# A change to a kernel

A Trainium2 kernel in raw Bass. Each change is traced through the code before it is run; then its result is given, and at the end why.

## The inputs

From the reference program:

~~~python
kernel_name = 'mk_conv_preact_d4_conv_nhwc768_r4_536b5c'
~~~

The reference program's inputs, by name, type and shape:

~~~text
x: float32 [1, 16, 16, 192]
L0_conv_qkv_w: float32 [192, 576]
L0_conv_qkv_b: float32 [576]
L0_conv_proj_w: float32 [192, 192]
L0_conv_proj_b: float32 [192]
L0_conv_rel_pos_h: float32 [31, 16]
L0_conv_rel_pos_w: float32 [31, 16]
L1_conv_wq: float32 [192, 192]
L1_conv_bq: float32 [192]
L1_conv_wk: float32 [192, 192]
L1_conv_bk: float32 [192]
L1_conv_wv: float32 [192, 192]
L1_conv_bv: float32 [192]
L1_conv_wo: float32 [192, 192]
L1_conv_bo: float32 [192]
L1_conv_attn_biases: float32 [12, 2]
L1_conv_ln1_g: float32 [192]
L1_conv_ln1_b: float32 [192]
L1_conv_ln3_g: float32 [192]
L1_conv_ln3_b: float32 [192]
L1_conv_w1: float32 [192, 768]
L1_conv_b1: float32 [768]
L1_conv_w2: float32 [768, 192]
L1_conv_b2: float32 [192]
L2_conv_registers: float32 [16, 192]
L2_conv_qkv_w: float32 [576, 192]
L2_conv_qkv_b: float32 [576]
L2_conv_out_w: float32 [192, 192]
L2_conv_out_b: float32 [192]
L3_conv_qkv_w: float32 [576, 192]
L3_conv_qkv_b: float32 [576]
L3_conv_proj_w: float32 [192, 192]
L3_conv_proj_b: float32 [192]
L3_conv_rel_pos_h: float32 [63, 16]
L3_conv_rel_pos_w: float32 [63, 16]
~~~

## The kernel

This version passes the check below. Parts that the changes do not touch are left out, as marked.

~~~python
from contextlib import ExitStack
import numpy as np
import concourse.bass as bass
from concourse import mybir
from concourse.alu_op_type import AluOpType as ALU
ACT = mybir.ActivationFunctionType
AX = mybir.AxisListType
F32 = mybir.dt.float32
F32R = mybir.dt.float32r
BF16 = mybir.dt.bfloat16
SIDE = 16
T = SIDE * SIDE
C = 192
CC = 96
NC = C // CC
HD = 16
NH = C // HD
HPC = CC // HD
P = 128
# ... lines 20 to 26 stand in the diff
COPY_OF = {h: c for c, heads in enumerate(COPIES) for h in heads}
REG_SLOTS = (2, 6, 10)
REL_PARTS = ((0, 0, slice(0, NG)), (0, 1, slice(0, NG)), (1, 0, slice(0, NG)), (1, 1, slice(0, 1)), (1, 1, slice(1, NG)))
AFTER_MAXIMA = (8, 9)
COPIED_AFTER = {1: 2, 2: 3, 4: 4, 6: 5, 7: 6}
NREG = 16
FF = 768
FM = FF // P
KEY0 = NREG
REG1 = KEY0 + T
KW = REG1 + 32
REACH = (SIDE // 2 + 3) * SIDE
WINDOW = NREG + REACH
GN_GROUP = C // 32
# ... lines 41 to 45 left out
LAYERS = 4
REL_LAYERS = (0, 3)
TURNED = HD // 2 * HPC
KEYS_AT = 64
PACKED = KEYS_AT + TURNED
Q2 = NG * P
BLOCKS = 7
FREE = P - BLOCKS * HD
Q_HIGH, Q_LOW, Q_AGAIN, ROW_HIGH, COL_HIGH, ROW_LOW, COL_LOW = range(BLOCKS)
# ... lines 55 to 59 left out
def build(nc, a, out):
    with ExitStack() as ctx:
        def sb(name, shape, dt=F32):
            return ctx.enter_context(nc.sbuf_tensor(name, shape, dt))
        def key_column(l):
            return Q2 if l in REL_LAYERS else C
        def rows_of(stack, block, first=0, last=T):
            return stack[FREE + block:P:BLOCKS, :, first:last]
        def ps(name, shape):
            return ctx.enter_context(nc.psum_tensor(name, shape, F32))
        X = sb("X", [CC, NC, T])
        XN = sb("XN", [CC, NC, T])
        FL = sb("FL", [CC, NC, T])
# ... lines 73 to 79 stand in the diff
        QF = sb("QF", [CC, NC, T])
        KF = sb("KF", [CC, NC, T])
        QH = sb("QH", [CC, NC, T], F32R)
        QL = sb("QL", [CC, NC, T], F32R)
        KH = sb("KH", [CC, NC, T], F32R)
        KL = sb("KL", [CC, NC, T], F32R)
        QHL = sb("QHL", [P, NG, T], F32R)
        RF = {part: sb(f"RF{part}", [TURNED, NC, T]) for part in "qk"}
        RH = sb("RH", [P, NG, T], F32R)
        RL = sb("RL", [P, NG, T], F32R)
        QS = [sb(f"QS{i}", [P, NH, T], F32R) for i in range(2)]
        KS = sb("KS", [P, NH, KW], F32R)
        VX = sb("VX", [P, 2, NH, 32])
# ... lines 93 to 95 left out
        NM = sb("NM", [P, len(TURNS), 2, 32], F32R)
# ... lines 97 to 102 left out
        GM = sb("GM", [CC, NC, 2])
        GT = sb("GT", [CC, 6, NC])
# ... lines 105 to 111 stand in the diff
        VECS = sb("VECS", [PACKED, 2 * len(VEC)])
        QBIAS = sb("QBIAS", [P, len(REL_LAYERS), NG])
        RELT = sb("RELT", [P, 4, GH * 32])
# ... lines 115 to 120 left out
        PCOL = sb("PCOL", [P, 3])
        ABT = sb("ABT", [P, 2, NH])
        ABH = sb("ABH", [P, 2, NH], F32R)
        ABL = sb("ABL", [P, 2, NH])
        ABS = sb("ABS", [P, 3, NH])
        REGT = sb("REGT", [CC, NC, P])
# ... lines 127 to 129 left out
        VRB = sb("VRB", [P, C])
# ... lines 131 to 133 left out
        RINGS = [[ps(f"RING{r}{i}", [P, 512]) for i in range(2)] for r in range(2)]
        PA = ps("PA", [P, 512])
        PB = ps("PB", [P, 512])
        PC = [ps(f"PC{i}", [P, 512]) for i in range(2)]
# ... lines 138 to 168 left out
        def rel_psum(l, w, b):
            terms = rel_bank(l, w, b)[0:64, 0:NG * P]
            if w == 0:
# ... lines 172 to 183 stand in the diff
            return (PC[0] if i else PA)[0:PACKED, T:2 * T]
        def rel_part(tile, w, b):
# ... lines 186 to 195 left out
        def turn_bank(t):
            return PC[1] if t in (1, 3) else PA
        def exponents(l, h):
            return RINGS[0][h % 2] if h in AFTER_MAXIMA else slot("e", l, h)
# ... lines 200 to 208 stand in the diff
        names += ["ident", "eps", "backgrounds", "warm", "keys zero", "act chain", "dve chain", "pool chain", "hot rows",
                  "one rows", "zero rows", "kr psum", "kr f", "kr parts", "kr stack", "vr psum", "vr", "ab cols",
# ... lines 211 to 227 stand in the diff
        signals |= {name: {1: 0} for name in ("kr f", "vr", "hid")}
        names += [name for name in signals if name not in names]
        sems = {name: ctx.enter_context(nc.semaphore(name.replace(" ", "_"))) for name in names}
        def sem(name):
            return sems[name]
        def upto(name, l, count):
            return sems[name], sum(c for k, c in signals[name].items() if k < l) + count
        def loaded(eng, *what):
            for name in what:
                eng.wait_ge(sem(f"{name} loaded"), 16)
        def vec(name, i, rows=slice(0, CC)):
            return VECS[rows, VEC[name] + i:VEC[name] + i + 1]
        block = ctx.enter_context(nc.Block())
        @block.sync
        def _(sync):
# ... lines 243 to 247 left out
            for l in range(LAYERS):
                def move(signal, stack, src, done, count=None):
                    sync.wait_ge(*upto(signal, l, count or signals[signal][l]))
                    sync.dma_start(stack.bitcast(F32), src.bitcast(F32)).then_inc(sem(done), 16)
                queries = QS[l % 2]
                if l == 1:
                    sync.wait_ge(sem("ab rows"), NH)
                if l not in REL_LAYERS:
                    for i in range(NC):
# ... lines 257 to 263 stand in the diff
                    move(signal, rows_of(queries, block)[:, g * GH:(g + 1) * GH], src[:, g, :],
                         ("q stack", "second heads", "third heads")[g], count)
# ... lines 266 to 268 left out
                def low_queries(g):
                    move_group("ql", Q_LOW, QHL[64:128], g, g + 1)
                high_queries(0)
                low_queries(0)
# ... lines 273 to 286 stand in the diff
            sync.wait_ge(sem("stored"), 32)
        @block.gpsimd
        def _(pool):
# ... lines 290 to 305 left out
            g.tensor_scalar(key_biases, key_biases, QK_SCALE, None, ALU.mult).then_inc(sem("k scaled"), 1)
            pool.wait_ge(sem("k scaled"), 1)
            def scale_keys(name, w, first=C):
                loaded(pool, name)
                g.tensor_scalar(w[:, :, first:first + C], w[:, :, first:first + C], QK_SCALE, None, ALU.mult)\
                    .then_inc(sem("k scaled"), 1)
# ... lines 312 to 328 stand in the diff
                    g.memset(QS[l % 2][0:GH, :, :].bitcast(F32), 0.0).then_inc(sem("rows clear"), 1)
                if l in REL_LAYERS:
                    for group, done in ((1, "second queries"), (2, "third queries")):
                        heads = slice(group * GH, (group + 1) * GH)
                        pool.wait_ge(*upto("qh", l, group + 1))
                        for block in (Q_AGAIN, Q_HIGH):
                            pool.dma_start(rows_of(QS[l % 2], block)[:, heads].bitcast(F32), QHL[0:64, group, :].bitcast(F32))\
                                .then_inc(sem(done), 16)
# ... lines 337 to 347 stand in the diff
                    scale_keys("w2", WQKV[2])
                    scale_keys("w1", WQKV[1])
                    loaded(pool, "wp")
                    for m in range(NC):
                        keys = WP[:, :, m * PACKED + KEYS_AT:(m + 1) * PACKED]
# ... lines 353 to 355 left out
                            pool.wait_ge(sem("pool chain"), 2)
                    ins.then_inc(sem("k scaled"), 1)
# ... lines 358 to 368 stand in the diff
                        for block, src in ((Q_HIGH, KRH), (Q_LOW, KRH), (Q_AGAIN, KRL)):
                            for i in range(NC):
                                pool.dma_start(rows_of(KS, block, col, col + NREG)[:, i * HPC:(i + 1) * HPC], src[:, i, :])\
                                    .then_inc(sem("kr stack"), 16)
# ... lines 373 to 376 left out
        def _(act):
            n = [0]
            def link(ins):
                n[0] += 1
                ins.then_inc(sem("act chain"), 1)
                act.wait_ge(sem("act chain"), n[0])
            A = nc.scalar.activation
# ... lines 384 to 409 left out
            def layer_norm(t):
# ... lines 411 to 414 left out
                A(Y0[:, :], PB[:, 0:2], ACT.Ln, bias=EPS[:, :]).then_inc(sem("ln ln"), 1)
                act.wait_ge(*upto("ln ln", t, 1))
                A(Y0[:, :], Y0[:, :], ACT.Exp, scale=-0.5).then_inc(sem("ln y0"), 1)
                g, b = ("ln1g", "ln1b") if t == 1 else ("ln3g", "ln3b")
                for i in range(NC):
                    act.wait_ge(*upto("ln t", t, i + 1))
# ... lines 421 to 433 stand in the diff
                        act.wait_ge(*upto("qf", 1, i + 1))
# ... lines 435 to 472 stand in the diff
                act.wait_ge(*upto("mt psum", l, t + 1))
                A(QS[l % 2][0:GH, heads[0]:heads[-1] + 1, :], turn_bank(t)[0:GH, None, 0:T].to_broadcast([GH, len(heads), T]),
                  ACT.Copy).then_inc(sem("mt"), 1)
# ... lines 476 to 481 left out
            def reg_probs(l, g):
# ... lines 483 to 485 left out
                A(PG[g % 2][:, :], slot("r", l, g)[:, 0:T], ACT.Exp).then_inc(sem("reg probs"), 1)
            act.preload_act_table_set("natural_log_exp_and_others")
            for l in range(LAYERS):
                squares(l)
                rsqrt_gn(l)
                if l == 0:
                    hot_rows()
                    rel_parts()
                if l == 1:
                    act.wait_ge(sem("backgrounds"), 6)
# ... lines 496 to 502 stand in the diff
                    if l == 2 and h in REG_SLOTS:
                        reg_probs(l, h // GH)
# ... lines 505 to 519 left out
        def _(dve):
            n = [0]
            def link(ins):
                n[0] += 1
                ins.then_inc(sem("dve chain"), 1)
                dve.wait_ge(sem("dve chain"), n[0])
# ... lines 526 to 528 left out
                V.tensor_copy(IDR[:, :], IDF[:, :]).then_inc(sem("idr"), 1)
            def rel_parts():
# ... lines 531 to 545 stand in the diff
                def row(n, i):
                    return GT[:, n, i:i + 1]
                def variance(i):
                    dve.wait_ge(*upto("gstats", l, i + 1))
                    mean, square = stats_psum(i)[:, 0:1], stats_psum(i)[:, 1:2]
                    V.tensor_scalar(row(0, i), mean, mean, square, ALU.mult, ALU.subtract).then_inc(sem("ve"), 1)
# ... lines 552 to 595 left out
            def rotated(part, i, dst, done):
# ... lines 597 to 599 left out
                rows = swapped_rows(part)
                V.scalar_tensor_tensor(out=RF[part][:, i, :], in0=swapped_psum(i)[rows], scalar=vec(f"b{part}p", i, rows),
                                       in1=ROPE[rows, 1, :], op0=ALU.add, op1=ALU.mult).then_inc(sem("turned"), 1)
                if part == "k" or i == 0:
                    dve.wait_ge(sem("turned"), 4 * i + (4 if part == "k" else 2))
                    V.tensor_tensor(dst[0:TURNED, i, :], dst[0:TURNED, i, :], RF[part][:, i, :], ALU.add).then_inc(sem(done), 1)
            def rotated_low(part, i, src, hi, lo):
                dve.wait_ge(*upto(f"{part}h", 1, i + 1))
                V.tensor_tensor(lo[:, i, :], src[:, i, :], hi[:, i, :].bitcast(F32), ALU.subtract)\
# ... lines 609 to 615 stand in the diff
                if l == 1:
                    loaded(dve, "rope")
                    for i in range(NC):
                        rotated("q", i, QF, "qf")
                        rotated("k", i, KF, "kf")
# ... lines 621 to 626 stand in the diff
                        for i in range(NC):
                            low_part(QL, "q", QH, "bq2", "qh", "ql", i)
# ... lines 629 to 646 stand in the diff
                V.tensor_reduce(NM[:, TURN_OF[h], :, h % GH],
                                MAXIMA[h % 3][:, 0:2 * n_keys].rearrange("p (q k) -> p q k", q=2),
                                AX.X, ALU.max, negate=True).then_inc(sem("max"), 1)
            def normalised(l, g):
                dve.wait_ge(*upto("pv", l, GH * (g + 1)))
# ... lines 652 to 656 left out
            def hot_rows():
                loaded(dve, "hot")
                V.tensor_copy(KS[:, HOT_HALF:NH, KEY0:REG1], HOT[:, None, :].to_broadcast([P, NH - HOT_HALF, T]))\
                    .then_inc(sem("hot rows"), 1)
            def registers():
# ... lines 662 to 671 stand in the diff
                    V.tensor_scalar(VR[q, j:NH:GH, 0:HD],
                                    VRB[q, :].rearrange("p (h d) -> p h d", h=NH)[:, j:NH:GH], PCOL[q, 2:3], None,
                                    ALU.mult).then_inc(sem("vr"), 1)
                    V.tensor_copy(VR[q, j:NH:GH, HD:32], PCOL[q, 2:3, None].to_broadcast([32, NG, HD]))\
                        .then_inc(sem("vr"), 1)
            selectors()
            loaded(dve, "x")
            for l in range(LAYERS):
# ... lines 680 to 684 left out
                if l == 1:
# ... lines 686 to 693 stand in the diff
                    normalised(l, g)
                    if l == 1 and g == 0:
                        register_values()
                if l != 1:
                    for i in range(NC):
                        dve.wait_ge(*upto("y psum", l, i + 1))
# ... lines 700 to 719 left out
        def _(pe):
            M = nc.tensor.matmul
            def keep_warm(bank, n):
                for _ in range(n):
                    M(bank, WARM[:, 0:P], WARM[:, :], start=True, stop=True)
# ... lines 725 to 732 left out
            def project(dst, w, c0, ready, n_ready):
                for k in range(NC):
                    chunk_ready(ready, n_ready, k)
                    ins = M(dst, w[:, k, c0:c0 + CC], XN[:, k, :], start=(k == 0), stop=(k == NC - 1))
                return ins
            def relative(l, w):
# ... lines 739 to 744 left out
                for i in range(SIDE):
                    terms = rel_bank(l, w, i // 8)[0:64, i % 8 * NG * SIDE:(i % 8 + 1) * NG * SIDE]
                    queries = QHL[:, :, i * SIDE:(i + 1) * SIDE] if w == 0 else QHL[:, :, i:T:SIDE]
                    for part in (RELH, RELL):
                        lhsT = part[:, table, (SIDE - 1 - i) * GH:(NREL - i) * GH]
                        ins = M(terms.rearrange("p (g c) -> p g c", g=NG), lhsT, queries, start=(part is RELH),
                                stop=(part is RELL))
                    if i % 8 == 7:
                        ins.then_inc(sem("rel psum"), 1)
# ... lines 754 to 762 stand in the diff
                if h >= 3:
                    pe.wait_ge(*upto("max", l, h - 2))
# ... lines 765 to 777 stand in the diff
                    else:
                        keys = slice(KEY0, REG1)
# ... lines 780 to 782 left out
                ins.then_inc(sem("max psum"), 1)
            def turn_maxima(l, t):
# ... lines 785 to 791 stand in the diff
                    pe.wait_ge(*upto("mt", l, COPY_OF[former[-1]] + 1))
                for q in range(2):
                    ins = M(turn_bank(t)[0:32, q * P:(q + 1) * P], NM[:, t, q, :], IDR[:, :], start=True, stop=True)
                ins.then_inc(sem("mt psum"), 1)
# ... lines 796 to 821 left out
                        pe.wait_ge(sem("vr"), 1 + 2 * GH)
# ... lines 823 to 845 left out
            def register_keys():
                s = RINGS[0][1]
                pe.wait_ge(sem("k scaled"), 2 + SCALED.index("w2"))
# ... lines 849 to 852 left out
                ins.then_inc(sem("kr psum"), 1)
            def register_values():
# ... lines 855 to 862 stand in the diff
                    chunk_ready(ready, n_ready, k)
                    ins = M(PA[0:CC, 0:T], ONESC[:, :], FL[:, k, :], start=(k == 0), stop=(k == NC - 1))
# ... lines 865 to 879 left out
            for l in range(LAYERS):
# ... lines 881 to 886 left out
                for i in range(NC):
# ... lines 888 to 892 left out
                    M(stats_psum(i), GAVG[:, :], SUMS[:, i, :], start=True, stop=True).then_inc(sem("gstats"), 1)
# ... lines 894 to 896 left out
                if l == 1:
                    register_values()
# ... lines 899 to 905 stand in the diff
                loaded(pe, f"w{l}")
                if l in REL_LAYERS:
                    for k in range(NC):
# ... lines 909 to 915 stand in the diff
                    for k in range(NC):
# ... lines 917 to 925 stand in the diff
                    pe.wait_ge(sem("k scaled"), 2 + SCALED.index("wp" if l == 1 else f"w{l}"))
# ... lines 927 to 934 left out
                    for m in range(1 if l == 2 else 0, NC):
                        for part, c0 in (("q", m * CC), ("k", C + m * CC)):
                            last = project(chunk_psum(part, l, m), WQKV[l], c0, *ready)
                            if l == 1 and part == "q":
                                for k in range(NC):
                                    chunk_ready(*ready, k)
# ... lines 941 to 959 stand in the diff
                if l >= 2:
                    pe.wait_ge(sem("rows clear"), l - 1)
# ... lines 962 to 971 stand in the diff
                keep_warm(spare, 2 if l in REL_LAYERS else 3)
# ... lines 973 to 1022 left out
                if l == 1:
# ... lines 1024 to 1036 left out
                    for c in range(FM):
                        pe.wait_ge(sem("hid"), c + 1)
                        for m in range(NC):
                            ins = M(y_psum(m), W2[:, c, m * CC:(m + 1) * CC], hidden(c), start=(c == 0),
                                    stop=(c == FM - 1), skip_group_check=True)
                            if c == FM - 1:
                                ins.then_inc(sem("ff psum"), 1)
# ... lines 1044 to 1056 stand in the diff
    def chunks(w):
        return np.ascontiguousarray(w.reshape(NC, CC, -1).transpose(1, 0, 2))
# ... lines 1059 to 1071 left out
    L = {k: np.asarray(v) for k, v in inp.items()}
    wqkv = [L["L0_conv_qkv_w"], np.concatenate([L["L1_conv_wq"], L["L1_conv_wk"], L["L1_conv_wv"]], 1),
            L["L2_conv_qkv_w"].T, L["L3_conv_qkv_w"].T]
    bqkv = [L["L0_conv_qkv_b"], np.concatenate([L["L1_conv_bq"], L["L1_conv_bk"], L["L1_conv_bv"]]),
            L["L2_conv_qkv_b"], L["L3_conv_qkv_b"]]
    wqkv = [qk_order(l, w) for l, w in enumerate(wqkv)]
    bqkv = [qk_order(l, b) for l, b in enumerate(bqkv)]
# ... lines 1079 to 1082 left out
        for w, first in ((q, 0), (k, KEYS_AT)):
# ... lines 1084 to 1091 left out
    for name, rows in (("bqp", slice(0, TURNED)), ("bkp", slice(KEYS_AT, PACKED))):
# ... lines 1093 to 1100 left out
    hot = np.zeros((P, T), f32)
    block = [slice(FREE + b, P, BLOCKS) for b in range(BLOCKS)]
    hot[block[ROW_HIGH]] = hot[block[ROW_LOW]] = row == k
    hot[block[COL_HIGH]] = hot[block[COL_LOW]] = col == k
    first = np.clip(np.arange(SIDE) - 3, 0, SIDE - 7)
# ... lines 1106 to 1115 left out
    for first in (0, KEYS_AT):
        rope[first:first + TURNED, 1] = np.repeat(np.concatenate([-sin, sin])[dims], HPC, 0)[:TURNED]
    group = np.arange(CC) // GN_GROUP
    pcol = np.zeros((P, 3), f32)
    pcol[block[ROW_HIGH], 0] = 1
    pcol[block[ROW_LOW], 1] = 1
# ... lines 1122 to 1124 left out
    abt = np.zeros((P, 2, NH), f32)
    abt[:] = L["L1_conv_attn_biases"].T
    regt = np.zeros((CC, NC, GH, 32), f32)
    regt[:, :, :, :NREG] = chunks(L["L2_conv_registers"].T)[:, :, None, :]
# ... lines 1129 to 1136 stand in the diff
    for l in range(LAYERS):
        arrays[f"w{l}"] = chunks(wqkv[l])
# ... lines 1139 to 1151 left out
~~~

## The check

Each version is built for the chip and then run in the instruction-level simulator with its race detector on. The run must end, and the outputs must be finite and agree with the reference within bounds. A version can fail by a data race, a semaphore race, a deadlock, NaN or inf, wrong values, a read of memory that it has not written, or a refusal by the build. The simulator fills memory that was never written with NaN and refuses most reads of bytes that still belong to an earlier tile.

## Change 1, to the kernel above

~~~diff
--- before.py
+++ after.py
@@ -20,7 +20,7 @@
 NG = 3
 GH = 4
 NPR = 6
-DMA_WARM = (6, 3, 2, 1)
+DMA_WARM = (2, 3, 3, 2)
 TURNS = ((0,), (1,), (2, 3), (4, 5), (6, 7), (8, 9, 10, 11))
 COPIES = ((0,), (1,), (2, 3), (4, 5), (6, 7), (8, 9), (10, 11))
 TURN_OF = {h: t for t, heads in enumerate(TURNS) for h in heads}
@@ -73,7 +73,6 @@
         DV = sb("DV", [CC, NC, T])
         SQ = sb("SQ", [CC, NC, T])
         EPS = sb("EPS", [P, 1])
-        ONES = sb("ONES", [1, P])
         VE = sb("VE", [P, 2])
         Y0 = sb("Y0", [P, 2])
         YN = sb("YN", [P, 2])
@@ -105,7 +104,7 @@
         WQKV = [sb(f"WQKV{l}", [CC, NC, key_column(l) + 2 * C]) for l in range(LAYERS)]
         WP = sb("WP", [CC, NC, NC * PACKED])
         WO = [sb(f"WO{l}", [P, NG, C]) for l in range(LAYERS)]
-        VB = sb("VB", [1, LAYERS, C])
+        VB = sb("VB", [P, LAYERS, C])
         W1 = sb("W1", [CC, NC, FF])
         W2 = sb("W2", [P, FM, C])
         B1 = sb("B1", [P, FM])
@@ -172,12 +171,9 @@
                 return terms.rearrange("p (r g c) -> p g r c", r=SIDE // 2, g=NG)
             return terms.rearrange("p (c g r) -> p g r c", c=SIDE // 2, g=NG)
         def q_psum(l, g):
-            return PA[:, g * T:(g + 1) * T] if g < 2 else slot("q", l, 0)[:, 0:T]
+            return (PA, PC[1], slot("q", l, 0))[g][:, 0:T]
         def chunk_psum(part, l, i):
-            bank = PA if part == "q" else PB
-            if l not in REL_LAYERS:
-                return (PC[part == "k"] if i else bank)[0:CC, 0:T]
-            return bank[0:CC, i * T:(i + 1) * T]
+            return (PC[part == "k"] if i else PA if part == "q" else PB)[0:CC, 0:T]
         def swapped_rows(part):
             return slice(KEYS_AT, PACKED) if part == "k" else slice(0, TURNED)
         def swapped_psum(i):
@@ -200,9 +196,9 @@
         def slot(*use):
             return RINGS[RING_OF[use[0]]][number[use] % 2]
         loads = [("x", X, "xT"), ("gavg", GAVG, "gavg"), ("vecs", VECS, "vecs"), ("w0", WQKV[0], "w0"), ("hot", HOT, "hot"),
-                 ("qbias", QBIAS, "qbias"), ("relt", RELT, "relt"), ("vb", VB, "vb"), ("pcol", PCOL, "pcol"), ("abt", ABT, "abt")]
+                 ("qbias", QBIAS, "qbias"), ("relt", RELT, "relt"), ("vb0", VB[:, 0, :], "vb0"), ("pcol", PCOL, "pcol"), ("abt", ABT, "abt")]
         later_loads = [
-                 ("wo0", WO[0], "wo0"), ("w2", WQKV[2], "w2"), ("regt", REGT, "regt"), ("w1", WQKV[1], "w1"), ("wp", WP, "wp"),
+                 ("wo0", WO[0], "wo0"), ("vb", VB[:, 1:LAYERS, :], "vb"), ("w2", WQKV[2], "w2"), ("regt", REGT, "regt"), ("w1", WQKV[1], "w1"), ("wp", WP, "wp"),
                  ("rope", ROPE, "rope"), ("wo1", WO[1], "wo1"), ("ff1", W1, "ff1"), ("ff2", W2, "ff2"),
                  ("b1", B1, "b1"), ("wo2", WO[2], "wo2"), ("w3", WQKV[3], "w3"), ("wo3", WO[3], "wo3")]
         names = [f"{name} loaded" for name, _, _ in loads + later_loads]
@@ -211,17 +207,20 @@
                   "ab rows", "mask rows", "k scaled", "rel hi", "rel lo", "idr", "rows clear", "stored", "hid psum", "hid", "ff psum"]
         signals = {name: {l: count for l in range(LAYERS)} for name, count in {
             "squares": NC, "gstats": NC, "ve": NC, "gm": NC, "nv": NC, "y0": NC, "xn": 2,
-            "v psum": 1, "k stack": 3 * 16, "max psum": NH, "max": NH, "v": 2, "mt psum": len(TURNS), "mt": len(COPIES),
+            "v psum": 1, "max psum": NH, "max": NH, "v": 2, "mt psum": len(TURNS), "mt": len(COPIES),
             "scores": NH, "probs": NH, "pv": NH, "o": NG, "y psum": NC}.items()}
         signals |= {name: {l: NC for l in range(LAYERS)} for name in ("kh", "kl")}
-        signals |= {"q psum": {0: NG, 1: NC, 2: NC, 3: NG}, "k psum": {0: 1, 1: NC, 2: NC, 3: 1},
+        signals |= {"q psum": {0: NG, 1: NC, 2: NC, 3: NG}, "k psum": {l: NC for l in range(LAYERS)},
                     "turned": {1: 4 * NC}, "qf": {1: NC}, "kf": {1: NC},
                     "qh": {0: NG, 1: NC, 2: NC, 3: NG}, "ql": {0: NG, 1: NC, 2: NC, 3: NG},
-                    "q stack": {l: (7 if l in REL_LAYERS else 3) * 16 for l in range(LAYERS)}, "later heads": {l: 4 * 16 for l in (1, 2)}, "later keys": {l: 2 * 16 for l in (1, 2)}}
+                    "q stack": {l: (5 if l in REL_LAYERS else 2) * 16 for l in range(LAYERS)},
+                    "k stack": {l: (3 if l in REL_LAYERS else 2) * 16 for l in range(LAYERS)},
+                    "later heads": {l: (1 if l in REL_LAYERS else 4) * 16 for l in range(LAYERS)}}
+        signals |= {name: {l: 2 * 16 for l in range(LAYERS)} for name in ("first rows", "later keys")}
         signals |= {"x": {l: 3 * NC if l == 1 else NC for l in range(LAYERS)}, "sums": {0: 1}}
         signals |= {name: {l: count for l in REL_LAYERS} for name, count in {
-            "rel psum": 4, "rel h": len(REL_PARTS), "rel l": len(REL_PARTS), "second heads": 4 * 16, "third heads": 4 * 16,
-            "second queries": 3 * 16, "third queries": 3 * 16}.items()}
+            "rel psum": 4, "rel h": len(REL_PARTS), "rel l": len(REL_PARTS), "second heads": 2 * 16, "third heads": 2 * 16,
+            "second queries": 5 * 16, "third queries": 5 * 16}.items()}
         signals |= {name: {t: count for t in (1, 3)} for name, count in {
             "ln mean": 1, "dev": 2, "sq": 2, "ln var psum": 1, "ln ve": 1, "ln ln": 1, "ln y0": 1, "ln yn": 1, "ln spread": 1, "ln t": 2, "ni": 2}.items()}
         signals |= {name: {2: NG} for name in ("reg psum", "reg probs")}
@@ -257,7 +256,8 @@
                         heads = slice(i * HPC, (i + 1) * HPC)
                         for block in (Q_HIGH, Q_AGAIN):
                             move("qh", rows_of(queries, block)[:, heads], QH[:, i, :], "later heads" if i else "q stack", i + 1)
-                        move("ql", rows_of(queries, Q_LOW)[:, heads], QL[:, i, :], "later heads" if i else "q stack", i + 1)
+                        if i:
+                            move("ql", rows_of(queries, Q_LOW)[:, heads], QL[:, i, :], "later heads", i + 1)
                         move("kl", rows_of(KS, Q_AGAIN, KEY0, REG1)[:, heads], KL[:, i, :], "later heads" if i else "k stack", i + 1)
                     continue
                 def move_group(signal, block, src, g, count):
@@ -273,14 +273,17 @@
                 if l == 0:
                     sync.wait_ge(sem("hot rows"), 2)
                 for block in (Q_HIGH, Q_LOW):
-                    move("kh", rows_of(KS, block, KEY0, REG1), KH[:, :, :], "k stack")
-                move("kl", rows_of(KS, Q_AGAIN, KEY0, REG1), KL[:, :, :], "k stack")
-                for g in range(NG):
-                    for w in range(2):
-                        for name, block, src in (("rel h", ROW_HIGH, RH), ("rel l", ROW_LOW, RL)):
-                            move_group(name, block + w, src[64 * w:64 * w + 64], g, (4 if g == 0 else 5) if w else 2)
+                    move("kh", rows_of(KS, block, KEY0, REG1)[:, 0:HPC], KH[:, 0, :], "k stack", 1)
+                move("kl", rows_of(KS, Q_AGAIN, KEY0, REG1)[:, 0:HPC], KL[:, 0, :], "k stack", 1)
+                def row_terms(g):
+                    for name, block, src in (("rel h", ROW_HIGH, RH), ("rel l", ROW_LOW, RL)):
+                        move_group(name, block, src[0:64], g, 2)
+                row_terms(0)
+                row_terms(1)
+                move("kl", rows_of(KS, Q_AGAIN, KEY0, REG1)[:, HPC:NH], KL[:, 1, :], "later heads", NC)
+                row_terms(2)
                 if l == 0:
-                    sync.wait_ge(*upto("third heads", 0, 4 * 16))
+                    sync.wait_ge(*upto("third heads", 0, 2 * 16))
                     load(later_loads)
             sync.wait_ge(*upto("x", 3, 1))
             sync.dma_start(out[:, 0, :], X[:, 0, :]).then_inc(sem("stored"), 16)
@@ -312,17 +315,25 @@
                 pool.wait_ge(sem("k scaled"), 2 + SCALED.index(name))
             scale_keys("w0", WQKV[0], Q2)
             for n, (tile, value) in enumerate((
-                    (ONES[:, :], 1.0), (VX[:, :, :, :], 1.0), (NM[:, 0:3].bitcast(F32), 0.0),
+                    (VX[:, :, :, :], 1.0), (NM[:, 0:3].bitcast(F32), 0.0),
                     (NM[:, 3:6].bitcast(F32), 0.0), (ONESC[:, :], 1.0 / C), (VR[:, :, :], 0.0))):
                 g.memset(tile, value).then_inc(sem("backgrounds"), 1)
                 pool.wait_ge(sem("backgrounds"), n + 1)
             pool.wait_ge(sem("hot rows"), 2)
             pool.dma_start(KS[0:GH, :, KEY0:REG1 + NREG], a["ones"]).then_inc(sem("one rows"), 16)
-            def move_later_keys(l):
-                pool.wait_ge(*upto("kh", l, NC))
-                for block in (Q_HIGH, Q_LOW):
-                    pool.dma_start(rows_of(KS, block, KEY0, REG1)[:, HPC:NH].bitcast(F32), KH[:, 1, :].bitcast(F32))\
-                        .then_inc(sem("later keys"), 16)
+            def move_first_rows(l):
+                pool.wait_ge(*upto("ql", l, 1))
+                pool.dma_start(rows_of(QS[l % 2], Q_LOW)[:, 0:HPC].bitcast(F32), QL[:, 0, :].bitcast(F32))\
+                    .then_inc(sem("first rows"), 16)
+                pool.wait_ge(*upto("kh", l, 1))
+                pool.dma_start(rows_of(KS, Q_LOW, KEY0, REG1)[:, 0:HPC].bitcast(F32), KH[:, 0, :].bitcast(F32))\
+                    .then_inc(sem("first rows"), 16)
+            def move_column_terms(l, g, done):
+                heads = slice(g * GH, (g + 1) * GH)
+                for name, block, src in (("rel h", COL_HIGH, RH), ("rel l", COL_LOW, RL)):
+                    pool.wait_ge(*upto(name, l, 5 if g else 4))
+                    pool.dma_start(rows_of(QS[l % 2], block)[:, heads].bitcast(F32), src[64:128, g, :].bitcast(F32))\
+                        .then_inc(sem(done), 16)
             for l in range(LAYERS):
                 if l >= 2:
                     pool.wait_ge(*upto("scores", l - 2, NH))
@@ -337,11 +348,23 @@
                         pool.wait_ge(*upto("ql", l, group + 1))
                         pool.dma_start(rows_of(QS[l % 2], Q_LOW)[:, heads].bitcast(F32), QHL[64:128, group, :].bitcast(F32))\
                             .then_inc(sem(done), 16)
+                    for group, done in enumerate(("first rows", "second queries", "third queries")):
+                        move_column_terms(l, group, done)
                 if l == 2:
-                    move_later_keys(2)
+                    move_first_rows(2)
                 if l == 0:
+                    loaded(pool, "abt", "pcol", "hot")
+                    g.tensor_scalar(ABH[:, :, :], ABT[:, :, :], 1.0, None, ALU.mult).then_inc(sem("ab cols"), 1)
                     pool.wait_ge(sem("ab cols"), 1)
-                    loaded(pool, "hot")
+                    g.tensor_tensor(ABL[:, :, :], ABT[:, :, :], ABH[:, :, :].bitcast(F32), ALU.subtract).then_inc(sem("ab cols"), 1)
+                    g.tensor_scalar(ABS[:, 0:2, :], ABH[:, :, :].bitcast(F32), PCOL[:, 0:1], None, ALU.mult).then_inc(sem("ab cols"), 1)
+                    pool.wait_ge(sem("ab cols"), 3)
+                    g.tensor_scalar(ABL[:, :, :], ABL[:, :, :], PCOL[:, 1:2], None, ALU.mult).then_inc(sem("ab cols"), 1)
+                    pool.wait_ge(sem("ab cols"), 4)
+                    g.tensor_tensor(ABS[:, 0:2, :], ABS[:, 0:2, :], ABL[:, :, :], ALU.add).then_inc(sem("ab cols"), 1)
+                    pool.wait_ge(sem("ab cols"), 5)
+                    g.tensor_tensor(ABS[:, 2, :], ABS[:, 0, :], ABS[:, 1, :], ALU.subtract).then_inc(sem("ab cols"), 1)
+                    pool.wait_ge(sem("ab cols"), 6)
                     for h in range(NH):
                         g.tensor_scalar(QS[1][:, h, :], HOT[:, :], ABS[:, 2, h:h + 1], ABS[:, 1, h:h + 1], ALU.mult, ALU.add).then_inc(sem("ab rows"), 1)
                         pool.wait_ge(sem("ab rows"), h + 1)
@@ -358,11 +381,12 @@
                     pool.wait_ge(sem("k scaled"), 2 + SCALED.index("wp"))
                     scale_keys("w3", WQKV[3], Q2)
                 if l == 1:
+                    pool.wait_ge(sem("ab rows"), NH)
+                    move_first_rows(1)
                     pool.wait_ge(sem("turned"), 6)
                     g.tensor_tensor(QF[0:TURNED, 1, :], QF[0:TURNED, 1, :], RF["q"][:, 1, :], ALU.add).then_inc(sem("qf"), 1)
                     pool.wait_ge(*upto("qh", 1, 2))
                     g.tensor_tensor(QL[:, 1, :], QF[:, 1, :], QH[:, 1, :].bitcast(F32), ALU.subtract).then_inc(sem("ql"), 1)
-                    move_later_keys(1)
                     pool.wait_ge(*upto("scores", 0, NH))
                     pool.wait_ge(sem("kr parts"), 2)
                     for col in (0, REG1):
@@ -421,13 +445,14 @@
                     A(XN[:, i, :], SQ[:, i, :], ACT.Identity, bias=vec(b, i), scale=vec(g, i))\
                         .then_inc(sem("ni"), 1)
             def k_high(l, i):
-                act.wait_ge(*upto("k psum", l, i + 1 if l == 2 else 1))
+                act.wait_ge(*upto("k psum", l, i + 1))
                 A(KH[:, i, :], chunk_psum("k", l, i), ACT.Identity, bias=vec(f"bk{l}", i)).then_inc(sem("kh"), 1)
-            def move_keys(l):
-                act.wait_ge(*upto("kh", l, 1))
-                for block in (Q_HIGH, Q_LOW):
-                    act.dma_start(rows_of(KS, block, KEY0, REG1)[:, 0:HPC].bitcast(F32), KH[:, 0, :].bitcast(F32))\
-                        .then_inc(sem("k stack"), 16)
+            def move_keys(l, i):
+                act.wait_ge(*upto("kh", l, i + 1))
+                heads = slice(i * HPC, (i + 1) * HPC)
+                for block in (Q_HIGH, Q_LOW) if i else (Q_HIGH,):
+                    act.dma_start(rows_of(KS, block, KEY0, REG1)[:, heads].bitcast(F32), KH[:, i, :].bitcast(F32))\
+                        .then_inc(sem("later keys" if i else "k stack"), 16)
             def queries_keys(l):
                 if l == 1:
                     for i in range(NC):
@@ -435,38 +460,30 @@
                         A(QH[:, i, :], QF[:, i, :], ACT.Copy).then_inc(sem("qh"), 1)
                         act.wait_ge(*upto("kf", 1, i + 1))
                         A(KH[:, i, :], KF[:, i, :], ACT.Copy).then_inc(sem("kh"), 1)
-                        if i == 0:
-                            move_keys(l)
+                        move_keys(l, i)
                 if l == 2:
                     for i in range(NC):
                         act.wait_ge(*upto("q psum", l, i + 1))
                         A(QH[:, i, :], chunk_psum("q", l, i), ACT.Identity, bias=vec("bq2", i))\
                             .then_inc(sem("qh"), 1)
                         k_high(l, i)
-                        if i == 0:
-                            move_keys(l)
+                        move_keys(l, i)
                 if l in REL_LAYERS:
                     if l == 0:
                         loaded(act, "qbias")
                     for g in range(NG):
-                        act.wait_ge(*upto("q psum", l, max(g + 1, 2)))
+                        act.wait_ge(*upto("q psum", l, g + 1))
                         A(QHL[:, g, :], q_psum(l, g), ACT.Identity, bias=QBIAS[:, REL_LAYERS.index(l), g:g + 1])\
                             .then_inc(sem("qh"), 1)
                 if l in REL_LAYERS:
-                    for i in range(NC):
-                        k_high(l, i)
+                    k_high(l, 0)
                     for w, b, groups in REL_PARTS:
                         act.wait_ge(*upto("rel psum", l, 2 * w + b + 1))
                         if groups.start:
                             act.wait_ge(*upto("rel l", l, len(REL_PARTS) - 1))
                         A(rel_part(RH, w, b)[:, groups], rel_psum(l, w, b)[:, groups], ACT.Copy).then_inc(sem("rel h"), 1)
-            def value_columns(l):
-                act.wait_ge(*upto("v psum", l, 1))
-                if l == 0:
-                    act.wait_ge(sem("backgrounds"), 2)
-                for c in range(2):
-                    A(VX[:, c, :, 0:HD], RINGS[0][0][:, c * C:(c + 1) * C].rearrange("p (h d) -> p h d", h=NH),
-                      ACT.Copy).then_inc(sem("v"), 1)
+                    k_high(l, 1)
+                    move_keys(l, 1)
             def maxima(l, c):
                 heads = COPIES[c]
                 t = TURN_OF[heads[0]]
@@ -496,7 +513,6 @@
                     layer_norm(1)
                     register_keys()
                 queries_keys(l)
-                value_columns(l)
                 for c in range(2):
                     maxima(l, c)
                 for h in range(NH):
@@ -531,15 +547,6 @@
                 dve.wait_ge(sem("rel hi"), 1)
                 V.tensor_tensor(RELL[:, :, :], RELT[:, :, :], RELH[:, :, :].bitcast(F32), ALU.subtract)\
                     .then_inc(sem("rel lo"), 1)
-            def bias_cols():
-                loaded(dve, "abt", "pcol")
-                r = slice(0, P)
-                link(V.tensor_copy(ABH[r], ABT[r]))
-                link(V.tensor_tensor(ABL[r], ABT[r], ABH[r].bitcast(F32), ALU.subtract))
-                link(V.tensor_scalar(ABS[r, 0:2], ABH[r].bitcast(F32), PCOL[r, 0:1], None, ALU.mult))
-                link(V.scalar_tensor_tensor(out=ABS[r, 0:2], in0=ABL[r], scalar=PCOL[r, 1:2], in1=ABS[r, 0:2],
-                                            op0=ALU.mult, op1=ALU.add))
-                V.tensor_tensor(ABS[r, 2], ABS[r, 0], ABS[r, 1], ALU.subtract).then_inc(sem("ab cols"), 1)
             def group_norm(l, dst):
                 if l == 0:
                     V.tensor_reduce(SUMS[:, :, 0], X[:, :, :], AX.X, ALU.add).then_inc(sem("sums"), 1)
@@ -609,7 +616,7 @@
                     .then_inc(sem(f"{part}l"), 1)
             def queries_keys(l):
                 def low_part(lo, part, hi, bias, ready, done, i):
-                    dve.wait_ge(*upto(ready, l, i + 1 if l == 2 else NC))
+                    dve.wait_ge(*upto(ready, l, i + 1))
                     V.scalar_tensor_tensor(out=lo[:, i, :], in0=chunk_psum(part, l, i),
                                            scalar=vec(bias, i), in1=hi[:, i, :].bitcast(F32), op0=ALU.add,
                                            op1=ALU.subtract).then_inc(sem(done), 1)
@@ -621,6 +628,8 @@
                         if i == 0:
                             dve.wait_ge(*upto("qf", 1, 1))
                             rotated_low("q", 0, QF, QH, QL)
+                        else:
+                            value_columns(1)
                         rotated_low("k", i, KF, KH, KL)
                 else:
                     if l == 2:
@@ -629,18 +638,26 @@
                             low_part(KL, "k", KH, "bk2", "kh", "kl", i)
                     else:
                         for g in range(NG):
-                            dve.wait_ge(*upto("qh", l, max(g + 1, 2)))
+                            dve.wait_ge(*upto("qh", l, g + 1))
                             V.scalar_tensor_tensor(out=QHL[64:128, g, :], in0=q_psum(l, g)[64:128],
                                                    scalar=QBIAS[64:128, REL_LAYERS.index(l), g:g + 1],
                                                    in1=QHL[64:128, g, :].bitcast(F32), op0=ALU.add, op1=ALU.subtract)\
                                 .then_inc(sem("ql"), 1)
-                        for i in range(NC):
-                            low_part(KL, "k", KH, f"bk{l}", "kh", "kl", i)
+                        low_part(KL, "k", KH, f"bk{l}", "kh", "kl", 0)
                 if l in REL_LAYERS:
                     for n_part, (w, b, groups) in enumerate(REL_PARTS):
                         dve.wait_ge(*upto("rel h", l, n_part + 1))
                         V.tensor_tensor(rel_part(RL, w, b)[:, groups], rel_psum(l, w, b)[:, groups],
                                         rel_part(RH, w, b)[:, groups].bitcast(F32), ALU.subtract).then_inc(sem("rel l"), 1)
+                    low_part(KL, "k", KH, f"bk{l}", "kh", "kl", 1)
+            def value_columns(l):
+                dve.wait_ge(*upto("v psum", l, 1))
+                if l == 0:
+                    loaded(dve, "vb0")
+                    dve.wait_ge(sem("backgrounds"), 1)
+                for c in range(2):
+                    V.tensor_tensor(VX[:, c, :, 0:HD], RINGS[0][0][:, c * C:(c + 1) * C].rearrange("p (h d) -> p h d", h=NH),
+                                    VB[:, l, :].rearrange("p (h d) -> p h d", h=NH), ALU.add).then_inc(sem("v"), 1)
             def maximum(l, h):
                 dve.wait_ge(*upto("max psum", l, h + 1))
                 n_keys = WINDOW if l == 2 else T
@@ -662,10 +679,11 @@
                 hi_lo(KRF[:, :, :], KRH[:, :, :], KRL[:, :, :], (sem("kr f"), NC), "kr parts", (sem("kr parts"), 1),
                       "kr parts")
                 dve.wait_ge(sem("vr psum"), 1)
-                V.tensor_copy(VRB[:, :], slot("vr", 1, 0)[:, 0:C]).then_inc(sem("vr"), 1)
+                loaded(dve, "vb")
+                V.tensor_tensor(VRB[:, :], slot("vr", 1, 0)[:, 0:C], VB[:, 2, :], ALU.add).then_inc(sem("vr"), 1)
             def register_values():
                 dve.wait_ge(sem("vr"), 1)
-                dve.wait_ge(sem("backgrounds"), 6)
+                dve.wait_ge(sem("backgrounds"), 5)
                 loaded(dve, "pcol")
                 for j in range(GH):
                     q = slice(32 * j, 32 * j + 32)
@@ -686,8 +704,8 @@
                     layer_norm(1)
                     registers()
                 queries_keys(l)
-                if l == 0:
-                    bias_cols()
+                if l != 1:
+                    value_columns(l)
                 for h in range(NH):
                     maximum(l, h)
                 for g in range(NG):
@@ -754,9 +772,8 @@
             def value_chunk(l, c):
                 s = RINGS[0][0][:, c * C:(c + 1) * C]
                 for k in range(NC):
-                    M(s, XN[:, k, c * P:(c + 1) * P], WQKV[l][:, k, key_column(l) + C:key_column(l) + 2 * C], start=(k == 0),
-                      stop=False)
-                ins = M(s, ONES[:, :], VB[0:1, l, :], start=False, stop=True)
+                    ins = M(s, XN[:, k, c * P:(c + 1) * P], WQKV[l][:, k, key_column(l) + C:key_column(l) + 2 * C],
+                            start=(k == 0), stop=(k == NC - 1))
                 if c:
                     ins.then_inc(sem("v psum"), 1)
             def for_maxima(l, h):
@@ -765,13 +782,13 @@
                 elif h == 2:
                     pe.wait_ge(*upto("v", l, 2))
                 s = MAXIMA[h % 3]
-                if h == HPC and l not in REL_LAYERS:
-                    pe.wait_ge(*upto("later heads", l, 4 * 16))
+                if h == HPC:
+                    pe.wait_ge(*upto("later heads", l, signals["later heads"][l]))
                     pe.wait_ge(*upto("later keys", l, 2 * 16))
                 if h in (GH, 2 * GH) and l in REL_LAYERS:
                     which = "second" if h == GH else "third"
-                    pe.wait_ge(*upto(f"{which} heads", l, 4 * 16))
-                    pe.wait_ge(*upto(f"{which} queries", l, 3 * 16))
+                    pe.wait_ge(*upto(f"{which} heads", l, 2 * 16))
+                    pe.wait_ge(*upto(f"{which} queries", l, 5 * 16))
                 for q in range(2):
                     if l == 2:
                         keys = slice(0, WINDOW) if q == 0 else slice(REG1 + NREG - WINDOW, REG1 + NREG)
@@ -785,7 +802,7 @@
                 pe.wait_ge(*upto("max", l, TURNS[t][-1] + 1))
                 if t == 0:
                     pe.wait_ge(sem("idr"), 1)
-                if t == 1 and l not in REL_LAYERS:
+                if t == 1:
                     pe.wait_ge(*upto("kl", l, NC))
                 if t >= 2:
                     former = TURNS[t - 1 if t == len(TURNS) - 1 else t - 2]
@@ -855,8 +872,7 @@
                 loaded(pe, "w2", "regt")
                 s = take("vr", 1, 0)
                 for k in range(NC):
-                    M(s[:, 0:C], REGT[:, k, :], WQKV[2][:, k, 2 * C:3 * C], start=(k == 0), stop=False)
-                ins = M(s[:, 0:C], ONES[:, :], VB[0:1, 2, :], start=False, stop=True)
+                    ins = M(s[:, 0:C], REGT[:, k, :], WQKV[2][:, k, 2 * C:3 * C], start=(k == 0), stop=(k == NC - 1))
                 ins.then_inc(sem("vr psum"), 1)
             def layer_norm(t, free, ready, n_ready):
                 for k in range(NC):
@@ -899,7 +915,7 @@
                     keep_warm(free, 2)
                 ready = upto("xn", l, NC)
                 if l == 1:
-                    pe.wait_ge(sem("backgrounds"), 6)
+                    pe.wait_ge(sem("backgrounds"), 5)
                     layer_norm(1, free, *ready)
                     register_keys()
                     ready = upto("ni", 1, NC)
@@ -909,7 +925,7 @@
                         chunk_ready(*ready, k)
                         for g in range(2):
                             ins = M(q_psum(l, g), WQKV[l][:, k, g * P:(g + 1) * P], XN[:, k, :],
-                                    start=(k == 0 and g == 0), stop=(k == NC - 1), skip_group_check=True)
+                                    start=(k == 0), stop=(k == NC - 1), skip_group_check=True)
                             if k == NC - 1:
                                 ins.then_inc(sem("q psum"), 1)
                     thirds = take("q", l, 0)[:, 0:T]
@@ -917,9 +933,7 @@
                         ins = M(thirds, WQKV[l][:, k, 2 * P:3 * P], XN[:, k, :], start=(k == 0), stop=(k == NC - 1))
                     ins.then_inc(sem("q psum"), 1)
                     pe.wait_ge(sem("k scaled"), 2 + SCALED.index(f"w{l}"))
-                    for m in range(NC):
-                        last = project(chunk_psum("k", l, m), WQKV[l], Q2 + m * CC, *ready)
-                    last.then_inc(sem("k psum"), 1)
+                    project(chunk_psum("k", l, 0), WQKV[l], Q2, *ready).then_inc(sem("k psum"), 1)
                 else:
                     if l == 1:
                         loaded(pe, "wp")
@@ -941,19 +955,18 @@
                                     last = M(swapped_psum(m), WP[:, k, m * PACKED:(m + 1) * PACKED], XN[:, k, :],
                                              start=(k == 0), stop=(k == NC - 1))
                             last.then_inc(sem(f"{part} psum"), 1)
-                if l == 0:
-                    pe.wait_ge(sem("backgrounds"), 1)
-                    loaded(pe, "vb")
                 if l in REL_LAYERS:
                     for w in range(2):
                         relative(l, w)
-                        keep_warm(RINGS[0][1][:, :], 1 if w else 3)
+                        keep_warm(RINGS[0][1][:, :], 2 if w else 1)
+                    pe.wait_ge(*upto("rel l", l, 2))
+                    project(chunk_psum("k", l, 1), WQKV[l], Q2 + CC, *ready).then_inc(sem("k psum"), 1)
                 for c in range(2):
                     value_chunk(l, c)
                 if l == 0:
                     pe.wait_ge(sem("one rows"), 16)
                     pe.wait_ge(sem("zero rows"), 1)
-                    pe.wait_ge(sem("backgrounds"), 4)
+                    pe.wait_ge(sem("backgrounds"), 3)
                 if l == 1:
                     pe.wait_ge(sem("ab rows"), NH)
                     pe.wait_ge(sem("kr f"), NC)
@@ -962,10 +975,11 @@
                 if l == 2:
                     pe.wait_ge(sem("mask rows"), 4 * 16)
                     pe.wait_ge(sem("kr stack"), 12 * 16)
-                pe.wait_ge(*upto("kl", l, NC if l in REL_LAYERS else 1))
+                pe.wait_ge(*upto("kl", l, 1))
                 keep_warm(PB[:, :], DMA_WARM[l])
                 pe.wait_ge(*upto("q stack", l, signals["q stack"][l]))
-                pe.wait_ge(*upto("k stack", l, 48))
+                pe.wait_ge(*upto("k stack", l, signals["k stack"][l]))
+                pe.wait_ge(*upto("first rows", l, 32))
                 spare = take("e", l, 1)[:, :]
                 for h in range(3):
                     for_maxima(l, h)
@@ -1044,13 +1058,12 @@
 def layouts(inp):
     f32 = np.float32
     heads = np.arange(NH)
-    order_rel = np.arange(C).reshape(HPC, NC, HD).transpose(1, 2, 0).reshape(C)
     order = np.arange(C).reshape(NC, HPC, HD).transpose(0, 2, 1).reshape(C)
     dims = np.arange(HD).reshape(2, 2, HD // 4).transpose(1, 0, 2).reshape(HD)
     order_turned = np.arange(C).reshape(NC, HPC, HD)[:, :, dims].transpose(0, 2, 1).reshape(C)
     order2 = np.arange(C).reshape(NG, GH, HD).transpose(0, 2, 1).reshape(NG, 64)
     def qk_order(l, w):
-        by_head = (order_rel, order_turned, order, order_rel)[l]
+        by_head = order_turned if l == 1 else order
         q = w[..., np.tile(order2, (1, 2)).reshape(Q2)] if l in REL_LAYERS else w[..., by_head]
         k = w[..., C + by_head]
         return np.concatenate([q, k, w[..., 2 * C:]], -1)
@@ -1129,8 +1142,8 @@
     arrays = {"xT": chunks(L["x"].reshape(T, C).T), "vecs": vecs, "gavg": (group[:, None] == group) / f32(GN_GROUP * T),
               "pcol": pcol, "relt": np.stack([toeplitz(L[f"L{l}_conv_rel_pos_{v}"]) for l in REL_LAYERS for v in "hw"], 1),
               "hot": hot, "ones": ones, "mask": mask, "abt": abt, "rope": rope, "regt": regt.reshape(CC, NC, P),
+              "vb0": np.broadcast_to(bqkv[0][-C:], (P, C)), "vb": np.broadcast_to(np.stack([b[-C:] for b in bqkv[1:]]), (P, LAYERS - 1, C)),
               "qbias": np.stack([bqkv[l][:Q2].reshape(NG, P).T for l in REL_LAYERS], 1),
-              "vb": np.stack([b[-C:] for b in bqkv])[None],
               "wp": chunks(packed(L["L1_conv_wq"], L["L1_conv_wk"]).reshape(C, NC * PACKED)),
               "ff1": chunks(L["L1_conv_w1"]), "ff2": L["L1_conv_w2"].reshape(FM, P, C).transpose(1, 0, 2),
               "b1": L["L1_conv_b1"].reshape(FM, P).T}
~~~

### Trace

1. Hunks in order.
   - DMA_WARM changes its keep-warm counts. ONES is removed. VB grows from [1, LAYERS, C] to [P, LAYERS, C].
   - `q_psum` becomes (PA, PC[1], slot q)[0:T]. `chunk_psum` places chunk 1 in PC for every layer.
   - Loads: vb splits into vb0 (VB[:, 0]) and a later vb (VB[:, 1:4]).
   - Signal tables: q stack, k stack, later heads, first rows, later keys, k psum, second/third heads and queries get new counts.
   - sync: moves of QL, KH, KL and the row terms are rearranged.
   - pool: the memset list loses ONES; `move_first_rows`, `move_column_terms` and the ABH/ABL/ABS arithmetic arrive; `move_later_keys` leaves.
   - act: `move_keys(l, i)` arrives, `k_high` is split and `value_columns` leaves.
   - dve: `bias_cols` leaves, `value_columns` arrives with VB added, and the `backgrounds` waits change.
   - pe: the ONES matmuls leave; chunk 1 of the keys moves after `relative`; the waits change.
   - layouts: the order of the rel layers, and the arrays vb0 and vb.

2. DMA counts in layer 0. Is "q stack" reached? PE waits for 5*16 = 80. `high_queries(0)` stands partly in left-out lines; with its two blocks it gives 32, `low_queries(0)` 16 and `row_terms(0)` 32, so 80. "k stack" is 48: two `kh` moves and one `kl` move of heads 0:HPC. "later heads" is 16: the `kl` move of HPC:NH. "later keys" is 32 from `move_keys(l, 1)`. "first rows" is 32 from `move_column_terms(l, 0, "first rows")`. "second heads" is 32 from `row_terms(1)`, and "second queries" is three blocks plus two column terms, 80. All agree.

3. Layers 1 and 2. q stack: Q_HIGH and Q_AGAIN of chunk 0, 32. k stack: act's Q_HIGH and sync's Q_AGAIN, 32. first rows: `move_first_rows`, 32. later heads: two qh, one ql and one kl for chunk 1, 64. later keys: 32 from act. These agree with the table.

4. Can a consumer start before chunk 1 of the rows lands? For h == HPC = 6, `pe.wait_ge(*upto("later heads", ...))` and the "later keys" wait now stand for every layer. Heads 0 to 5 need only chunk 0, which is matched by `order`: the rel layers now use the same head order as layer 2, and KH[:, 0] holds heads 0 to 5. Group 1 of queries is guarded at h = 4 and group 2 at h = 8. That closes.

5. PSUM reuse in layer 0. Chunk 1 of the keys goes to PC[1], which earlier held q group 1. PE first takes `pe.wait_ge(*upto("rel l", l, 2))`; DVE issues those after its three "ql" operations, and "rel l" 2 follows two subtracts. The body of `rel_bank` is left out, so which bank each part uses cannot be read. `turn_bank(1)` is PC[1], and `if t == 1: pe.wait_ge(*upto("kl", l, NC))` covers the last reader of the key chunk for all layers.

6. The value path. `value_columns` on DVE reads RINGS[0][0] and VB, and writes VX. For l = 0 it waits on vb0 and `backgrounds` >= 1. The memset list is now VX (1), NM 0:3 (2), NM 3:6 (3), ONESC (4), VR (5), so 1 is VX: right. For l = 1, VB[:, 1] comes with "vb"; `registers()` runs earlier on DVE and has `loaded(dve, "vb")`, so the data has landed. PE at h == 2 waits on "v" 2, and DVE issues `value_columns` before the first `maximum`, so no cycle arises there. Each `tensor_tensor` has one PSUM input, which the Trainium skill's PSUM page permits for VectorE.

7. The Pool arithmetic. ABH is followed by a wait for 1; ABL and ABS increment to 2 and 3, then a wait for 3; later steps wait 4, 5 and 6 before ABS[:, 2] is used for the rows. Each dependent read has a wait, as the GPSIMD page demands for consecutive Pool instructions. `loaded(pool, "abt", "pcol", "hot")` covers the inputs, and all operands lie in SBUF.

8. The `backgrounds` counter, over all its waiters. Increments: `for n, (tile, value) in enumerate(...)` with `.then_inc(sem("backgrounds"), 1)`. Six entries stood there before; five stand after. Each pass waits for n + 1, with n from 0 to 4, which fits a counter that starts at zero and ends at 5.
   - PE layer 0: 4 becomes 3 (both NM). PE layer 1: 6 becomes 5. The wait for 1 on ONES is gone.
   - DVE: `value_columns` 1; `register_values` 6 becomes 5.
   - act: the old wait for 2 left with `value_columns`.
   - act main loop: `if l == 1: act.wait_ge(sem("backgrounds"), 6)`.

9. Is that last wait altered? The listing places it directly before "lines 496 to 502 stand in the diff". The hunk `@@ -496,7 +513,6 @@` begins with `layer_norm(1)` and removes only `value_columns(l)`. The preceding hunk covers old lines 435 to 472. So the line at 495 remains and still asks for 6.

10. Could a sixth increment come from elsewhere? No other printed line increments `backgrounds`. An increment in left-out code would have made the old total 7, one more than any wait asked for; one earlier than the memsets would have let the n + 1 waits pass early. The printed lines leave the counter at 5.

11. Consequence. At l = 1 ScalarE stops at that wait, before `layer_norm(1)`. "ln ln" and "ln y0" are never signalled, so DVE never produces "ni", and PE's `ready = upto("ni", 1, NC)` is never met. Pool and sync then halt on their layer 1 signals. Nothing can raise the counter later.

12. Weighing. The counts and added reads of layer 0 check, apart from `rel_bank`, whose bank assignment is not visible. The stale wait on 6 is certain on every schedule and stops the run in layer 1. The forecast is a hang on ScalarE's wait for `backgrounds`.

Verdict before the run: it deadlocks (chance of passing: 3 in 100).

### Result

The version deadlocked.

~~~text
DeadlockException: Deadlock detected!
simulate(): machine quiescent with 41 timeline(s) still parked — deadlock:
  core 0 I-106: parked on SemWait { wait: SyncWait { sync_type: semaphore, id: 178, ant_name: Some("qh"), wait_mode: sem_ge_imm, wait_value: Some(4), wait_reg: None }, receive_overhead_ns: 0 }
  core 0 I-1479: parked on SemWait { wait: SyncWait { sync_type: semaphore, id: 196, ant_name: Some("sq"), wait_mode: sem_ge_imm, wait_value: Some(1), wait_reg: None }, receive_overhead_ns: 29 }
  core 0 I-272: parked on SemWait { wait: SyncWait { sync_type: semaphore, id: 179, ant_name: Some("ql"), wait_mode: sem_ge_imm, wait_value: Some(4), wait_reg: None }, receive_overhead_ns: 8 }
  core 0 I-428: parked on SemWait { wait: SyncWait { sync_type: semaphore, id: 126, ant_name: Some("backgrounds"), wait_mode: sem_ge_imm, wait_value: Some(6), wait_reg: None }, receive_overhead_ns: 4 }
[cut]
~~~

## Trying a fix

Steps 8 to 11 of the trace found this fault. The message's semaphore "backgrounds", parked at wait_value 6, is ScalarE's layer 1 wait; five memsets leave it at 5. The parked "sq", "qh" 4 and "ql" 4 are layer 1 waits downstream. The wait has to ask for 5.

~~~diff
--- before.py
+++ after.py
@@ -510,5 +510,5 @@
                     rel_parts()
                 if l == 1:
-                    act.wait_ge(sem("backgrounds"), 6)
+                    act.wait_ge(sem("backgrounds"), 5)
                     layer_norm(1)
                     register_keys()
~~~

Five increments satisfy the wait for 5, which still means that every memset of the list has finished, so ScalarE enters the layer 1 norm. Layer 0 already ran through, which settles its DMA counts. Risks left are those the hang hid, such as wrong values, a race on the rows or on a PSUM bank in layers 1 to 3, or a count in left-out lines. The printed counts agree, so a pass is more likely than not. Chance of passing: 77 in 100.

The patched version passed the check.

The run confirms the cause: the one lowered count is all that separates the hang from the pass, so the waits, races and values of layers 1 to 3 hold as well, in the simulator; the patched version was not run on a chip. The patch cures the fault. The wait still covers all five memsets, adds no order and gives up no part of the change. The printed code shows no other place to mend.

## Why change 1 failed

The rule that decides comes from the code: a `wait_ge` above the total of all increments never passes. Before the change the ONES memset, first in Pool's list, supplied one of six increments, so the total reached 6 and ScalarE's wait was met. A chip would hang too: the count is fixed by the program, and the Trainium skill's page on debugging hangs names unsatisfiable semaphore waits as a usual cause (not run).

The trace in hindsight. The forecast before the run was right, by the real cause. Steps 8 and 9 decided it.

Step 11 is false in one clause: "so DVE never produces "ni"". The increment on "ni" sits on ScalarE's own `A(XN[:, i, :], SQ[:, i, :], ACT.Identity, ...)`. The consequence holds, since ScalarE never gets there. The message also shows a wait for "sq" at 1, so PE likely parks inside its layer norm before it needs "ni".

Step 7 overstates the GPSIMD page: it asks for a wait where a Pool instruction reads partitions that a different core wrote in the preceding one, not for every dependent pair. The waits are there all the same, so nothing in the forecast hangs on it.

Step 5 left `rel_bank`'s banks open. The patched version passes with them unchanged, which settles that doubt for the simulator only. Step 2 inferred the count of `high_queries(0)`, whose body is left out, and step 10 inferred that no hidden increment exists; the deadlock confirms step 10.

To carry over. When a change removes an instruction that increments a shared counting semaphore, recount the total and compare it with every wait on that name on every engine, including waits that stand just outside the edited hunks.
